# A change to a kernel

A Trainium2 kernel in raw Bass. Each change is traced through the code before it is run; then its result is given, and at the end why.

## The inputs

From the reference program:

~~~python
kernel_name = 'mk_seq_preln_d1_jaxref_r8_a2981b'
_drawn_inputs = setup_inputs
def setup_inputs(seed: int=0):
    np.random.seed(seed)
    _w = jnp.asarray
    def _L0_attn_setup():
        import jax, jax.numpy as jnp
        import numpy as np
        D_K, D_MODEL, NUM_HEADS = (64, 128, 16)
        def _xavier(key, shape):
            fan_in, fan_out = (shape[-2], shape[-1])
            limit = float(np.sqrt(6.0 / (fan_in + fan_out)))
            return jax.random.uniform(key, shape, jnp.float32, -limit, limit)
        key = jax.random.key(seed)
        kx, kq, kk, kv, ko = jax.random.split(key, 5)
        x = jax.random.normal(kx, (2, 256, D_MODEL), dtype=jnp.float32)
        w_q = _xavier(kq, (NUM_HEADS, D_MODEL, D_K))
        w_k = _xavier(kk, (NUM_HEADS, D_MODEL, D_K))
        w_v = _xavier(kv, (NUM_HEADS, D_MODEL, D_K))
        w_o = _xavier(ko, (NUM_HEADS * D_K, D_MODEL))
        return {'x': x, 'w_q': w_q, 'w_k': w_k, 'w_v': w_v, 'w_o': w_o}
    _L0_attn_in = _L0_attn_setup()
    def _L0_ffn_setup():
        import math
        import jax, jax.numpy as jnp
        import numpy as np
        B, S, D, F, E = (8, 256, 128, 512, 8)
        CAPACITY_FACTOR = 1.0
        key = jax.random.key(seed)
        k1, k2, k3, k4 = jax.random.split(key, 4)
        x = jax.random.normal(k1, (B, S, D), dtype=jnp.float32)
        Wr = jax.random.normal(k2, (D, E), dtype=jnp.float32) * (1.0 / math.sqrt(D))
        W1 = jax.random.normal(k3, (E, D, F), dtype=jnp.float32) * (1.0 / math.sqrt(D))
        W2 = jax.random.normal(k4, (E, F, D), dtype=jnp.float32) * (1.0 / math.sqrt(F))
        return {'x': x, 'Wr': Wr, 'W1': W1, 'W2': W2}
    _L0_ffn_in = _L0_ffn_setup()
    _d = {'L0_attn_x': _L0_attn_in['x'], 'L0_attn_w_q': _L0_attn_in['w_q'], 'L0_attn_w_k': _L0_attn_in['w_k'], 'L0_attn_w_v': _L0_attn_in['w_v'], 'L0_attn_w_o': _L0_attn_in['w_o'], 'L0_ffn_Wr': _L0_ffn_in['Wr'], 'L0_ffn_W1': _L0_ffn_in['W1'], 'L0_ffn_W2': _L0_ffn_in['W2']}
    _x0 = _d['L0_attn_x']
    _d['L0_attn_x'] = jax.random.normal(jax.random.fold_in(jax.random.key(seed), 1), (4, 1024, 128), dtype=_x0.dtype)
    del _x0
    return _d
def setup_inputs(seed=0):
    import zlib
    import numpy as np
    out = dict(_drawn_inputs(seed))
    spreads = {}
    factors = {}
    for name, (base, spread) in spreads.items():
        noise = np.random.default_rng([zlib.crc32(name.encode()), seed]).standard_normal(out[name].shape)
        drawn = base * np.exp(spread * noise) if base else spread * noise
        out[name] = jnp.asarray(drawn.astype(out[name].dtype))
    for name, factor in factors.items():
        out[name] = (out[name] * factor).astype(out[name].dtype)
    return out
~~~

## The kernel

This version passes the check below. Parts that the changes do not touch are left out, as marked.

~~~python
from contextlib import ExitStack
import concourse.bass as bass
from concourse import mybir
F32 = mybir.dt.float32
F32R = mybir.dt.float32r
I32 = mybir.dt.int32
U32 = mybir.dt.uint32
BF16 = mybir.dt.bfloat16
ALU = mybir.AluOpType
ACT = mybir.ActivationFunctionType
AX_X = mybir.AxisListType.X
P = 128
HALF = 512
EPS = 1e-5
OCTS = 4
def block_kernel(nc, x_in, w_q, w_k, w_v, w_o, w_r, w_1, w_2, out):
    B, S, D = x_in.shape
    H, _, DK = w_q.shape
    E, _, F = w_1.shape
    T = B * S
    TT = T // P
    QT = S // P
    KT = S // P
    HT = HALF // P
    PAIRS = B * H // 2
    HALVES = 2 * PAIRS
# ... lines 27 to 29 left out
    ST = CAP // P
# ... lines 31 to 40 left out
    W = 2 * D + 2
    slots_d = nc.dram_tensor("tokens_by_slot", (E * CAP, W), F32, kind="Internal").ap()
    out_rows = out.rearrange("b s d -> (b s) d")
    with ExitStack() as ctx:
        def sb(name, shape, dt=F32):
            return ctx.enter_context(nc.sbuf_tensor(name, shape, dt))
        def sem(name):
            return ctx.enter_context(nc.semaphore(name))
        x2 = sb("x2", [P, TT * D])
        ring = sb("ring", [P, KT * S])
        ident = sb("ident", [P, P])
        upper = sb("upper", [P, P], BF16)
        ones_b = sb("ones_b", [P, P], BF16)
        moments = sb("moments", [P, 2 * B, QT, 2])
        moment_parts = sb("moment_parts", [P, QT, 6])
        roots = sb("roots", [P, 2 * B, 3, QT])
        rows = [sb(f"rows{i}", [P, QT, W]) for i in range(2)]
        blank = sb("blank", [P, W])
        wr = sb("wr", [P, E])
        ex = sb("shifted_logits", [P, TT * E])[:, :].rearrange("p (t e) -> p t e", e=E)
        iota_e = sb("expert_no", [P, QT * E])[:, :].rearrange("p (t e) -> p t e", e=E)
        hot_b = sb("one_hot_b", [P, TT * E], BF16)
# ... lines 63 to 68 stand in the diff
            w1_sb = sb_later("w1", [P, E * F])
            w2_sb = sb_later("w2", [P, FC * E * D])
# ... lines 71 to 80 left out
        h2T = hT[:, 0:S]
        wst = [sb(f"wst{i}", [P, 6 * DK]) for i in range(2)]
        wo = [sb(f"wo{i}", [P, D]) for i in range(2)]
# ... lines 84 to 88 left out
        zr = [sb(f"zr{i}", [P, HALF]) for i in range(2)]
        zT = [sb(f"zT{i}", [P, HALF]) for i in range(2)]
        sums = sb("sums", [P, HALF])
        mxw = [sb(f"mxw{i}", [P, 2 * HT]) for i in range(2)]
        mxt = [sb(f"mxt{i}", [2 * HT, P], F32R) for i in range(2)]
        ones = sb("ones", [P, DK])
        XE = min(E, KT * S // (ST * W))
# ... lines 96 to 98 left out
        def P_tile(kt, p):
            at = (2 * kt + p) * HALF
            return ring[:, at:at + HALF]
        def P_both(kt):
            return ring[:, kt * S:(kt + 1) * S]
        ps_w = ctx.enter_context(nc.psum_tensor("ps_w", [P, 2 * S], F32))
        ps_m = [ctx.enter_context(nc.psum_tensor(f"ps_m{i}", [P, S], F32)) for i in range(2)]
        ps_s = [ps_w[:, i * HALF:(i + 1) * HALF] for i in range(3)]
        ps_z = ps_w[:, 3 * HALF:4 * HALF]
        ps_v = [[m[:, :] for m in ps_m], [ps_w[:, 0:S], ps_w[:, S:2 * S]]]
        lent_qk, lent_turn = ps_m[1][:, 0:HALF], ps_m[1][:, HALF:S]
        lent_out, lent_max = ps_m[0][:, 0:HALF], ps_m[0][:, HALF:S]
# ... lines 111 to 119 left out
        wo_loaded = [sem(f"wo_loaded{i}") for i in range(2)]
# ... lines 121 to 124 left out
        moments_ready = sem("moments_ready")
        root_ready = sem("root_ready")
# ... lines 127 to 144 left out
        maxed = sem("maxed")
# ... lines 146 to 152 left out
        sums_done = sem("sums_done")
        sums_copied = sem("sums_copied")
        z_copied = sem("z_copied")
        recip_done = sem("recip_done")
# ... lines 157 to 165 stand in the diff
        slots_cleared = sem("slots_cleared")
        w1_loaded = sem("w1_loaded")
        w2_loaded = sem("w2_loaded")
        h2_ready = sem("h2_ready")
        sum_copied = sem("sum_copied")
        h2_turned = sem("h2_turned")
        h2T_ready = sem("h2T_ready")
        logits_done = sem("logits_done")
        shifted = sem("shifted")
# ... lines 175 to 178 left out
        ranks_read = sem("ranks_read")
# ... lines 180 to 193 left out
        def h_tok(b):
# ... lines 195 to 205 stand in the diff
            return [ps_z, lent_out][e % 2][:, st * P:(st + 1) * P]
# ... lines 207 to 209 left out
        first_q = [ps_m[1][:, 0:HALF], ps_s[0]]
# ... lines 211 to 217 stand in the diff
            for j in range(PAIRS):
                pair(j, j % 2, j // HP)
        SPLIT_IN = {0: 0}
# ... lines 221 to 228 left out
        ROUTED = [(b, 0, QT) for b in range(B - 1)] + [(B - 1, g * HT, HT) for g in range(2)]
        def part_of(u):
            b, t0, nt = ROUTED[u]
            return slice(b * QT + t0, b * QT + t0 + nt)
# ... lines 233 to 238 left out
        def known(j, *which):
            return j in which
        @block.sync
        def _(sp):
# ... lines 243 to 315 left out
            def pair(j, par, b):
# ... lines 317 to 327 left out
                if not last:
                    if not known(j, 0):
                        sp.wait_ge(wo_done, 2 * j)
# ... lines 331 to 334 left out
            def store_residual(b):
# ... lines 336 to 342 stand in the diff
            load_tokens(3)
            sp.dma_start(wr[:, :], w_r).then_inc(wr_loaded, 16)
            in_order(sp, pair)
            sp.wait_ge(scores_ready, UNITS * HALVES)
# ... lines 347 to 362 left out
        def _(pool):
# ... lines 364 to 377 left out
            def then(ins):
                steps[0] += 1
                ins.then_inc(root_chain, 1)
                pool.wait_ge(root_chain, steps[0])
            def inverse_root(n):
                v, y, t = (roots[:, n, k, :] for k in range(3))
                pool.wait_ge(moments_ready, 2 * n + 2)
                then(pool.tensor_scalar(v, moments[:, n, :, 1], EPS, None, ALU.add))
                then(pool.tensor_scalar(y.bitcast(I32), v.bitcast(I32), -0.5, float(0x5F3759DF), ALU.mult, ALU.add))
                for step in range(3):
                    then(pool.tensor_tensor(t, y, y, ALU.mult))
                    then(pool.tensor_tensor(t, t, v, ALU.mult))
                    then(pool.tensor_scalar(t, t, -0.5, 1.5, ALU.mult, ALU.add))
                    if step < 2:
                        then(pool.tensor_tensor(y, y, t, ALU.mult))
                then(pool.tensor_tensor(y, y, t, ALU.mult))
                then(pool.tensor_tensor(t, moments[:, n, :, 0], y, ALU.mult))
                pool.tensor_scalar(t, t, -1.0, 0.0, ALU.mult, ALU.add).then_inc(root_ready, 1)
# ... lines 396 to 407 left out
            def number_rows(b):
                if b == 0:
                    pool.wait_ge(slots_cleared, 16 * (E * CAP // CLEARED))
                if b >= 2:
                    pool.wait_ge(scattered[b - 2], 16 * QT)
                pool.iota(rows[b % 2][:, :, W - 1].bitcast(I32), pattern=[[P, QT]], base=b * S,
                          channel_multiplier=1).then_inc(row_numbers, 1)
            def scatter(u, tiles):
                b, t0, nt = ROUTED[u]
# ... lines 417 to 422 stand in the diff
                        out=slots_d, in_=rows[b % 2][:, t, :], in_offset=None,
# ... lines 424 to 429 left out
            def split_low_tokens(b, g):
                pool.wait_ge(high_split, 2 * b + g + 1)
                c, at = slice(g * HALF, (g + 1) * HALF), b * S + g * HALF
                pool.tensor_tensor(h_low[:, c], hT[:, at:at + HALF], h_high[:, c].bitcast(F32),
                                   ALU.subtract).then_inc(low_split, 1)
            def add_up(j, h, kt):
# ... lines 436 to 440 left out
                else:
                    pool.wait_ge(summed, 7 * (2 * j + h) + kt - 1)
                    before = acc[h][:, :]
                pool.tensor_tensor(acc[h][:, :], before, P_both(kt), ALU.add).then_inc(summed, 1)
            def pair(j, par, b):
                for h in range(2):
# ... lines 447 to 453 stand in the diff
                        if early(j, 0) is not None and (h, kt) == (0, 5):
# ... lines 455 to 478 left out
        def _(act):
            def copy_hT(b, g):
                n = 2 * b + g
                act.wait_ge(h_turned, n + 1)
                act.activation(hT[:, n * HALF:(n + 1) * HALF], turn_bank(b, g),
                               ACT.Copy).then_inc(hT_ready, 1)
            for g in range(2):
                copy_hT(0, g)
            def copy_h2T(b, g):
# ... lines 488 to 497 stand in the diff
            def shares(u):
                act.wait_ge(shifted, u + 1)
# ... lines 500 to 506 stand in the diff
                                         bias=roots[:, n, 2, t:t + 1], scale=roots[:, n, 1, t:t + 1])
                ins.then_inc(done, 1)
# ... lines 509 to 512 left out
                normalise(b, b, g, lambda t: h_tok(b)[:, t, :], h_ready)
# ... lines 514 to 519 stand in the diff
                              blank[:, :].rearrange("p (o w) -> p o w", o=1).to_broadcast([P, CLEARED // P, W])
                              ).then_inc(slots_cleared, 16)
            def cast_first(done, bank, to, c):
                act.wait_ge(qk_done, done)
                for p, r in enumerate((slice(0, DK), slice(DK, P))):
                    act.activation(to[0][p][r, c], bank[r, :], ACT.Copy).then_inc(first_cast, 1)
            def cast_qk(j, par, use):
                s = use % 2
                bank = qk_bank(j, use)
# ... lines 529 to 548 left out
            def copy_max(j, h, bank):
                act.wait_ge(c_turned, 2 * j + h + 1)
                act.activation(mxt[h][:, :], bank[0:2 * HT, 0:P], ACT.Copy).then_inc(c_copied, 1)
            def copy_z(j, h):
                act.wait_ge(pv_done, 2 * (2 * j + h) + 2)
                if not known(j, 0):
                    act.wait_ge(z_ready, 2 * j + h - 1)
# ... lines 556 to 563 stand in the diff
                    if k == 0:
                        act.wait_ge(pv_done, 4 * j + oct - 1)
                    act.wait_ge(summed, 7 * (2 * j + h - 1) + max(kt, 1))
                act.wait_ge(scores_ready, 2 * UNITS * j + 8 * oct + k + 1)
                act.activation(P_tile(kt, p), ps_s[k % 3][:, :], ACT.Exp, scale=SCALE).then_inc(exp_done, 1)
            def pair(j, par, b):
                nxt = 1 - par
                last = known(j, LAST)
                for oct in range(OCTS):
                    if oct == 0 and not known(j, 0):
                        copy_z(j - 1, 1)
                    if oct == 1 and not known(j, 0):
# ... lines 576 to 582 stand in the diff
                    if known(j, 0) and oct == 0:
# ... lines 584 to 624 left out
            for g in range(2):
                act.activation(first_keys[:, g * HALF:(g + 1) * HALF], first_k[g], ACT.Copy).then_inc(first_copied, 1)
            copy_max(0, 0, lent_max)
            cast_first(4, first_q[1], queriesA, second_half)
            cast_qk(1, 1, 0)
# ... lines 630 to 650 stand in the diff
                if e >= 2:
                    act.wait_ge(up_done, FC * (e - 1))
                act.activation(xeT_high[e % 2][:, :], ps_t[e % 2], ACT.Copy).then_inc(xeT_split, 1)
# ... lines 654 to 665 left out
        def _(dve):
            dve.memset(ident[:, :], 1.0).then_inc(dve_consts, 1)
            dve.memset(upper[:, :], 1.0).then_inc(dve_consts, 1)
            dve.memset(ones[:, :], 1.0).then_inc(dve_consts, 1)
            dve.memset(ones_b[:, :], 1.0).then_inc(dve_consts, 1)
            steps = [0]
            def then(ins):
# ... lines 673 to 678 stand in the diff
                for t in range(g * HT, (g + 1) * HT):
                    i = b * QT + t
                    ins = dve.bn_stats(moment_parts[:, t, :], x2[:, i * D:(i + 1) * D])
                then(ins)
                for t in range(g * HT, (g + 1) * HT):
                    ins = dve.bn_aggr(moments[:, n, t, :], moment_parts[:, t, :])
                ins.then_inc(moments_ready, 1)
# ... lines 686 to 688 left out
            def inverse_root(n, c):
                v, y, t = (roots[:, n, k, c] for k in range(3))
                dve.wait_ge(moments_ready, 2 * n + -(-c.stop // HT))
# ... lines 692 to 700 stand in the diff
                                            roots[:, 0, 1, t:t + 1], ALU.subtract, ALU.mult)
                ins.then_inc(h_ready, 1)
# ... lines 703 to 709 left out
            dve.memset(blank[:, W - 1:W].bitcast(I32), T).then_inc(blank_ready, 1)
            def wide(a, nt):
                return a.rearrange("p (t o) -> p t o", o=1).to_broadcast([P, nt, E])
# ... lines 713 to 731 stand in the diff
                then(dve.tensor_reduce(first_e, marked, AX_X, ALU.min))
                dve.tensor_tensor(hot_of(u).rearrange("p (t e) -> p t e", e=E), marked, wide(first_e, nt),
                                  ALU.is_equal).then_inc(onehot_ready, 1)
# ... lines 735 to 739 left out
            def find_slots(u, bank):
                nt, t = ROUTED[u][2], part_of(u)
                made, kept, last_step = steps_of(u, bank)
                rank, past = (last_step[:, :, k] for k in range(2))
                first_e, slot = (cols[:, k, t] for k in (1, 2))
                dve.wait_ge(ranks_done, u + 1)
                then(dve.tensor_tensor(kept, made, hot_of(u).rearrange("p (t e) -> p t e", e=E), ALU.mult))
                then(dve.tensor_reduce(rank, kept, AX_X, ALU.add))
                dve.tensor_scalar(past, rank, float(CAP), float(E * CAP), ALU.is_ge, ALU.mult)
                then(dve.scalar_tensor_tensor(out=slot, in0=first_e, scalar=float(CAP), in1=rank,
                                              op0=ALU.mult, op1=ALU.add))
                dve.scalar_tensor_tensor(out=scatter_at[:, t], in0=past, scalar=float(E * CAP), in1=slot,
                                         op0=ALU.add, op1=ALU.add).then_inc(ranks_read, 1)
# ... lines 753 to 766 left out
            def low_first(cast, bank, high, rest, c):
                for p, r in enumerate((slice(0, DK), slice(DK, P))):
                    dve.wait_ge(first_cast, cast + p + 1)
                    dve.tensor_tensor(rest[p][r, c], bank[r, :], high[0][p][r, c].bitcast(F32),
                                      ALU.subtract).then_inc(first_low, 1)
            def reduce_max(v, h, qt, p, banks=0):
                dve.wait_ge(m_done[p], v + 1)
# ... lines 774 to 797 stand in the diff
                before = (j - 1) // HP
                for oct in range(OCTS):
# ... lines 800 to 805 left out
                    if oct == 0 and not first:
                        scale_z(j - 1, 0)
                    if oct == 2 and not first:
# ... lines 809 to 816 stand in the diff
                        low_qk(j + 1, 2 + oct)
                    if oct >= 2 and not known(j, LAST - 1, LAST):
                        low_qk(j + 2, oct - 2)
                    if oct in (1, 3) and not first:
# ... lines 821 to 827 stand in the diff
                    if routed(j, "d") is not None and oct == 0:
# ... lines 829 to 833 left out
                        reduce_max(v, h, qt, 0)
# ... lines 835 to 841 stand in the diff
                        first_moments(early(j, 1), oct // 2)
# ... lines 843 to 854 left out
            low_qk(1, 0)
# ... lines 856 to 898 stand in the diff
                if e < E - 1:
                    dve.wait_ge(down_done, e + 1)
                if e >= 2:
                    dve.wait_ge(stored[e % 2], 16 * ST * (e // 2))
                for n in range(ST):
                    if e == E - 1:
                        dve.wait_ge(last_down, n + 1)
                    dve.scalar_tensor_tensor(out=ye[e % 2][:, n * D:(n + 1) * D], in0=down_bank(e, n),
                                             scalar=xe(e)[:, n, 2 * D:2 * D + 1], in1=xe(e)[:, n, D:2 * D],
                                             op0=ALU.mult, op1=ALU.add).then_inc(ye_ready, 1)
# ... lines 909 to 918 left out
            for e in range(E):
                if e >= 2:
                    dve.wait_ge(down_done, e - 1)
                for c in range(0, FC, 2):
# ... lines 923 to 933 stand in the diff
# ... lines 934 to 938 left out
            def turn_h(b, g):
                pe.wait_ge(h_ready, 2 * b + g + 1)
                for i in range(HT):
                    mm = pe.transpose(turn_bank(b, g)[:, i * P:(i + 1) * P], h_tok(b)[:, HT * g + i, :], ident[:, :])
# ... lines 943 to 1016 left out
            def values(j, par, oct):
# ... lines 1018 to 1022 left out
                for i in range(4):
                    kt = 4 * (oct % 2) + i
                    pe.wait_ge(exp_done, 2 * UNITS * j + 8 * oct + 2 * i + 2)
                    for p in range(2):
                        mm = pe.matmul(ps_z[p * DK:(p + 1) * DK, :],
# ... lines 1028 to 1039 stand in the diff
                                   start=(by_pe == 0), stop=True)
                mm.then_inc(sums_done, 1)
            def project_out(j, par, h, bank):
                pe.wait_ge(wo_loaded[par], 16 * (j // 2) + 16)
                pe.wait_ge(z_ready, 2 * j + h + 1)
                for i in range(HT):
                    mm = pe.matmul(bank[:, i * P:(i + 1) * P], zT[h][:, i * P:(i + 1) * P], wo[par][:, :],
                                   start=True, stop=True)
                mm.then_inc(wo_done, 1)
# ... lines 1049 to 1064 stand in the diff
                pe.wait_ge(onehot_ready, u + 1)
                if u > 0:
                    pe.wait_ge(totals_ready, u)
                pe.matmul(bank[:, 0:nt * E], upper[:, :], hot_of(u), start=True, stop=False, skip_group_check=True)
                for t in range(nt - 1):
                    one = hot_of(u)[:, t * E:(t + 1) * E].rearrange("p (o e) -> p o e", o=1)
                    mm = pe.matmul(made[:, t + 1:nt, :], ones_b[:, :], one.to_broadcast([P, nt - 1 - t, E]),
                                   start=False, stop=(u == 0 and t == nt - 2), skip_group_check=True)
                for w in range(u):
                    mm = pe.matmul(made, ones_b[:, :], totals[:, w:w + 1, :].to_broadcast([P, nt, E]),
                                   start=False, stop=(w == u - 1), skip_group_check=True)
                mm.then_inc(ranks_done, 1)
            def pair(j, par, b):
# ... lines 1078 to 1080 left out
                for oct in range(OCTS):
# ... lines 1082 to 1084 left out
                    for k in range(3):
                        if k == 2 and (oct == 3 and not last or oct == 1 and not first):
                            pe.wait_ge(sums_copied, 2 * j + (oct - 1) // 2)
                        scores(j, par, oct, k)
                    if not last and oct < 2:
                        pe.wait_ge(maxed, all_out - 1)
                        project_qk(j + 1, nxt, 1 if first and oct == 0 else 2 + oct, next_b)
# ... lines 1092 to 1097 stand in the diff
                        pe.wait_ge(maxed, all_out)
# ... lines 1099 to 1105 left out
                        turn_h(*turn)
# ... lines 1107 to 1113 stand in the diff
                        turn_max(j, 1, lent_max)
# ... lines 1115 to 1149 left out
                            max_scores(v, nxt, 1, second)
# ... lines 1151 to 1157 stand in the diff
                    if oct == 2:
# ... lines 1159 to 1186 left out
            max_scores(5, 0, 1, 1)
# ... lines 1188 to 1210 stand in the diff
                pe.wait_ge(xe_loaded[e % XE], 16 * (e // XE + 1))
                if e >= 2:
                    pe.wait_ge(xeT_ready, e - 1)
                for i in range(ST):
                    mm = pe.transpose(ps_t[e % 2][:, i * P:(i + 1) * P], xe(e)[:, i, 0:D], ident[:, :])
                mm.then_inc(xe_turned, 1)
            def down(e):
                if e >= 2:
                    pe.wait_ge(ye_ready, ST * (e - 1))
                for i in range(2):
                    pe.wait_ge(relu_done[i], FC // 2 * (e + 1))
                for st in range(ST):
                    for c in range(FC):
                        mm = pe.matmul(down_bank(e, st),
                                       rT[e % 2][:, c * HALF + st * P:c * HALF + (st + 1) * P],
                                       w2_sb[:, (c * E + e) * D:(c * E + e + 1) * D], start=(c == 0), stop=(c == FC - 1))
                    if e == E - 1:
                        mm.then_inc(last_down, 1)
                if e < E - 1:
                    mm.then_inc(down_done, 1)
# ... lines 1231 to 1233 left out
            for e in range(E):
# ... lines 1235 to 1237 left out
                for c in range(FC):
# ... lines 1239 to 1242 left out
                    pe.matmul(ps_s[n % 2][:, :], w1_low[:, w], xeT_high[e % 2][:, :], start=True, stop=False)
# ... lines 1244 to 1251 stand in the diff
    import numpy as _np
# ... lines 1253 to 1266 left out
~~~

## The check

Each version is built for the chip and then run in the instruction-level simulator with its race detector on. The run must end, and the outputs must be finite and agree with the reference within bounds. A version can fail by a data race, a semaphore race, a deadlock, NaN or inf, wrong values, a read of memory that it has not written, or a refusal by the build. The simulator fills memory that was never written with NaN and refuses most reads of bytes that still belong to an earlier tile. The race detector takes semaphore waits and drains, with what follows from them, as order. Queue order serves between TensorE's matmuls and transposes, except in the row-tile case below; on another engine it does not order a compute instruction's write after an earlier compute instruction's read, whatever the distance. It also counts as data races, when nothing orders them, two engines on one PSUM bank and 32-partition quadrant, reads included; two matmuls from different row tiles of one tiling mode into one bank and quadrant; and two Pool instructions in which different Q7 cores both read or both write the same 16 partitions, the cores being counted from each operand's start partition. A wait on an engine's compute instruction covers its earlier compute instructions. Most reads of SBUF or PSUM bytes last written under another tensor's name are refused, padding included.

## Change 1, to the kernel above

~~~diff
--- before.py
+++ after.py
@@ -63,6 +63,7 @@
         totals = sb("totals", [P, B, E], BF16)
         cols = sb("routing_columns", [P, 4, TT])
         scatter_at = sb("scatter_at", [P, TT], I32)
+        end_scale = sb("end_scale", [P, 2, HT, 2])
         with ExitStack() as later:
             def sb_later(name, shape, dt=F32):
                 return later.enter_context(nc.sbuf_tensor(name, shape, dt))
@@ -157,9 +158,13 @@
         z_ready = sem("z_ready")
         wo_done = sem("wo_done")
         wo_added = sem("wo_added")
-        last_scaled = sem("last_scaled")
-        last_out = sem("last_out")
-        last_added = sem("last_added")
+        sums_turned = sem("sums_turned")
+        end_inverse = sem("end_inverse")
+        end_out = sem("end_out")
+        end_added = sem("end_added")
+        end_centred = sem("end_centred")
+        end_turned = sem("end_turned")
+        end_copied = sem("end_copied")
         last_down = sem("last_down")
         blank_ready = sem("blank_ready")
         row_numbers = sem("row_numbers")
@@ -195,11 +200,12 @@
             return rows[0][:, :, (b % 2) * D:(b % 2 + 1) * D]
         def turn_bank(b, g):
             return ps_s[g] if b == 0 else lent_turn
-        def turn2_bank(b, g):
-            return ps_s[g] if b == B - 1 else lent_turn
         def sums_bank(j, h):
             return lent_qk if (j, h) == (LAST, 0) else ps_s[2]
-        last_banks = [lent_out, lent_max, ps_s[1], ps_s[0]]
+        end_heads = [lent_max, lent_turn]
+        end_sums = [lent_qk, ps_z]
+        end_turns = [[lent_qk, lent_max], [lent_qk, ps_s[0]]]
+        end_steps = [lent_out, ps_s[1]]
         def down_bank(e, st):
             if e == E - 1:
                 return [lent_out, lent_max, ps_s[2], lent_turn][st][:, 0:P]
@@ -211,7 +217,7 @@
         first_keys = ring[:, 0:S]
         first_rest_k, first_rest_q = (a[:, :].bitcast(F32R) for a in acc)
         block = ctx.enter_context(nc.Block())
-        LAST_BY_PE = 4
+        LAST_BY_PE = 2
         CLEAR_FROM, CLEARED = 3, 2 * P
         LAST = PAIRS - 1
         def in_order(engine, pair):
@@ -336,7 +342,7 @@
                 if b < B - 1:
                     sp.wait_ge(wo_added, 2 * HP * (b + 1))
                 else:
-                    sp.wait_ge(last_added, 4)
+                    sp.wait_ge(end_added, QT)
                 sp.dma_start(out_t[b], x2[:, b * S:(b + 1) * S].rearrange("p (n d) -> p n d", d=D)
                              ).then_inc(residual_stored, 16)
             place_first()
@@ -417,6 +423,7 @@
                 pool.wait_ge(row_numbers, b + 1)
                 pool.wait_ge(index_ready, u + 1)
                 pool.wait_ge(sum_copied, 2 * b + (t0 + nt) // HT)
+                pool.wait_ge(h2_ready, 2 * b + (t0 + nt) // HT)
                 for t in tiles:
                     i = b * QT + t
                     pool.indirect_dma_start(
@@ -447,7 +454,7 @@
                     for kt in range(1, KT - LAST_BY_PE if known(j, LAST) and h == 1 else KT):
                         if (h, kt) == (0, 4) and not known(j, LAST - 1, LAST):
                             split_low_weights(j + 2, par)
-                        if j in SPLIT_IN and kt == 5:
+                        if j in SPLIT_IN and kt == (3 if known(j, 0) and h == 1 else 5):
                             split_low_tokens(SPLIT_IN[j], h)
                         if early(j, 1) is not None and (h, kt) == (1, 1):
                             inverse_root(early(j, 1))
@@ -488,10 +495,12 @@
                 if b > 0:
                     act.wait_ge(logits_done, b)
                 act.wait_ge(h2_turned, 2 * b + g + 1)
-                act.activation(h2T[:, g * HALF:(g + 1) * HALF], turn2_bank(b, g),
-                               ACT.Copy).then_inc(h2T_ready, 1)
+                act.activation(h2T[:, g * HALF:(g + 1) * HALF], lent_turn, ACT.Copy).then_inc(h2T_ready, 1)
             def copy_sums(b, g):
-                act.wait_ge(h2_ready, 2 * b + g + 1)
+                if b < B - 1:
+                    act.wait_ge(h2_ready, 2 * b + g + 1)
+                else:
+                    act.wait_ge(end_added, (g + 1) * HT)
                 at = b * S + g * HALF
                 act.activation(rows[b % 2][:, g * QT // 2:(g + 1) * QT // 2, D:2 * D],
                                x2[:, at:at + HALF].rearrange("p (t d) -> p t d", d=D), ACT.Copy).then_inc(sum_copied, 1)
@@ -500,7 +509,7 @@
                 e = ex[:, part_of(u), :]
                 act.activation(e, e, ACT.Exp).then_inc(route_exp, 1)
             def normalise(n, b, g, tile, done):
-                act.wait_ge(root_ready, n + g if n == 2 * B - 1 else n)
+                act.wait_ge(root_ready, n)
                 for t in range(g * HT, (g + 1) * HT):
                     i = b * QT + t
                     ins = act.activation(tile(t), x2[:, i * D:(i + 1) * D], ACT.Identity,
@@ -514,6 +523,18 @@
             def second_norm(b, g):
                 act.wait_ge(row_numbers, b + 1)
                 normalise(B + b, b, g, lambda t: rows[b % 2][:, t, 0:D], h2_ready)
+            def end_copy(h, k):
+                at = (2 * h + k) * 2 * P
+                act.wait_ge(end_turned, 2 * h + k + 1)
+                act.activation(h2T[:, at:at + 2 * P], end_turns[h][k][:, 0:2 * P], ACT.Copy).then_inc(end_copied, 1)
+            def end_norm(h):
+                n, b = 2 * B - 1, B - 1
+                act.wait_ge(root_ready, n + h)
+                act.wait_ge(end_turned, 2 * h + 2)
+                for t in range(h * HT, (h + 1) * HT):
+                    ins = act.activation(rows[b % 2][:, t, 0:D], rows[b % 2][:, t, 0:D], ACT.Copy,
+                                         scale=roots[:, n, 1, t:t + 1])
+                ins.then_inc(h2_ready, 1)
             def clear_slots(n):
                 act.wait_ge(blank_ready, 2)
                 act.dma_start(slots_d[n * CLEARED:(n + 1) * CLEARED, :].rearrange("(p n) w -> p n w", p=P),
@@ -556,8 +577,11 @@
                 act.activation(zr[h][:, :], ps_z[:, :], ACT.Copy).then_inc(z_copied, 1)
             def copy_sums_out(j, h):
                 act.wait_ge(sums_done, 2 * j + h + 1)
-                act.wait_ge(z_ready, 2 * j + h)
-                act.activation(sums[:, :], ps_s[2][:, :], ACT.Copy).then_inc(sums_copied, 1)
+                if (j, h) == (LAST, 1):
+                    act.wait_ge(sums_turned, 1)
+                else:
+                    act.wait_ge(z_ready, 2 * j + h)
+                act.activation(sums[:, :], sums_bank(j, h), ACT.Copy).then_inc(sums_copied, 1)
             def unit(j, oct, k):
                 h, kt, p = oct // 2, 4 * (oct % 2) + k // 2, k % 2
                 if p == 0 and not (known(j, 0) and h == 0):
@@ -576,7 +600,7 @@
                         copy_sums_out(j - 1, 1)
                     if oct == 2:
                         copy_z(j, 0)
-                    if oct == 3 and not last:
+                    if oct == 3:
                         copy_sums_out(j, 0)
                     for k in range(3):
                         unit(j, oct, k)
@@ -630,21 +654,25 @@
             copy_v(0, 0, 0, ps_s[2])
             copy_v(0, 0, 1, ps_z)
             in_order(act, pair)
+            act.wait_ge(logits_done, B - 1)
+            end_copy(0, 0)
+            end_copy(0, 1)
             copy_z(LAST, 1)
+            copy_sums(B - 1, 0)
+            end_norm(0)
+            shares(B - 1)
+            copy_sums_out(LAST, 1)
             def split_high_w1(experts):
                 act.wait_ge(w1_loaded, 16)
                 for e in experts:
                     piece = slice(e * F, (e + 1) * F)
                     act.activation(w1_high[:, piece], w1_sb[:, piece], ACT.Copy).then_inc(w1_split, 1)
-            second_norm(B - 1, 0)
-            copy_h2T(B - 1, 0)
-            copy_sums(B - 1, 0)
             split_high_w1(range(E // 2))
-            second_norm(B - 1, 1)
-            shares(B - 1)
-            copy_h2T(B - 1, 1)
+            end_copy(1, 0)
+            end_copy(1, 1)
             copy_sums(B - 1, 1)
             shares(B)
+            end_norm(1)
             split_high_w1(range(E // 2, E))
             def high_tokens(e):
                 act.wait_ge(xe_turned, e + 1)
@@ -673,6 +701,10 @@
                 steps[0] += 1
                 ins.then_inc(chain, 1)
                 dve.wait_ge(chain, steps[0])
+            def newton(v, y, t):
+                then(dve.scalar_tensor_tensor(out=t, in0=y, scalar=-0.5, in1=y, op0=ALU.mult, op1=ALU.mult))
+                then(dve.tensor_tensor(t, t, v, ALU.mult))
+                return dve.scalar_tensor_tensor(out=y, in0=t, scalar=1.5, in1=y, op0=ALU.add, op1=ALU.mult)
             def find_moments(n, b, g):
                 if n > 0:
                     dve.wait_ge(moments_ready, 2 * n + g)
@@ -692,9 +724,7 @@
                 then(dve.tensor_scalar(v, moments[:, n, c, 1], EPS, None, ALU.add))
                 then(dve.tensor_scalar(y.bitcast(I32), v.bitcast(I32), -0.5, float(0x5F3759DF), ALU.mult, ALU.add))
                 for _ in range(3):
-                    then(dve.scalar_tensor_tensor(out=t, in0=y, scalar=-0.5, in1=y, op0=ALU.mult, op1=ALU.mult))
-                    then(dve.tensor_tensor(t, t, v, ALU.mult))
-                    then(dve.scalar_tensor_tensor(out=y, in0=t, scalar=1.5, in1=y, op0=ALU.add, op1=ALU.mult))
+                    then(newton(v, y, t))
             def first_norm(g):
                 for t in range(g * HT, (g + 1) * HT):
                     ins = dve.tensor_scalar(h_tok(0)[:, t, :], x2[:, t * D:(t + 1) * D], moments[:, 0, t, 0:1],
@@ -713,19 +743,17 @@
             def second_moments(b, g):
                 dve.wait_ge(wo_added, 2 * HP * (b + 1))
                 find_moments(B + b, b, g)
-            def last_root(g):
-                n, c = 2 * B - 1, slice(g * HT, (g + 1) * HT)
-                inverse_root(n, c)
-                dve.scalar_tensor_tensor(out=roots[:, n, 2, c], in0=moments[:, n, c, 0], scalar=-1.0,
-                                         in1=roots[:, n, 1, c], op0=ALU.mult, op1=ALU.mult).then_inc(root_ready, 1)
             def choose(u, bank):
+                ended = u >= B - 1
                 nt, t = ROUTED[u][2], part_of(u)
                 made, same, marked = steps_of(u, bank)
                 top, first_e = (cols[:, k, t] for k in range(2))
                 dve.wait_ge(logits_done, u + 1)
                 dve.wait_ge(consts, 3)
                 then(dve.tensor_reduce(top, made, AX_X, ALU.max))
-                dve.tensor_tensor(ex[:, t, :], made, wide(top, nt), ALU.subtract).then_inc(shifted, 1)
+                ins = dve.tensor_tensor(ex[:, t, :], made, wide(top, nt), ALU.subtract)
+                if not ended:
+                    ins.then_inc(shifted, 1)
                 then(dve.tensor_tensor(same, made, wide(top, nt), ALU.is_equal))
                 then(dve.scalar_tensor_tensor(out=marked, in0=same, scalar=-float(E), in1=iota_e[:, 0:nt, :],
                                               op0=ALU.mult, op1=ALU.add))
@@ -774,24 +802,69 @@
                 dve.tensor_reduce(mxw[h][:, p * HT + qt:p * HT + qt + 1], ps_v[banks][p], AX_X, ALU.max).then_inc(maxed, 1)
             def recip(j, h, quarter):
                 c = slice(quarter * P, (quarter + 1) * P)
-                if known(j, LAST):
-                    dve.wait_ge(sums_done, 2 * j + h + 1)
-                    at = sums_bank(j, h)[:, c]
-                    dve.reciprocal(at, at).then_inc(recip_done, 1)
-                else:
-                    dve.wait_ge(sums_copied, 2 * j + h + 1)
-                    dve.reciprocal(sums[:, c], sums[:, c]).then_inc(recip_done, 1)
+                dve.wait_ge(sums_copied, 2 * j + h + 1)
+                dve.reciprocal(sums[:, c], sums[:, c]).then_inc(recip_done, 1)
             def scale_z(j, h):
                 dve.wait_ge(recip_done, 4 * (2 * j + h) + 4)
                 dve.wait_ge(z_copied, 2 * j + h + 1)
                 if not known(j, 0):
                     dve.wait_ge(wo_done, 2 * j + h - 1)
-                by = sums_bank(j, h) if known(j, LAST) else sums
-                dve.tensor_tensor(zT[h][:, :], by[:, :], zr[h][:, :], ALU.mult).then_inc(z_ready, 1)
+                dve.tensor_tensor(zT[h][:, :], sums[:, :], zr[h][:, :], ALU.mult).then_inc(z_ready, 1)
             def add_out(j, h, b, bank):
                 dve.wait_ge(wo_done, 2 * j + h + 1)
                 at = x2[:, b * S + h * HALF:b * S + (h + 1) * HALF]
                 dve.tensor_tensor(at, bank, at, ALU.add).then_inc(wo_added, 1)
+            def end_half(h):
+                n, b = 2 * B - 1, B - 1
+                dve.wait_ge(sums_turned, h + 1)
+                dve.wait_ge(row_numbers, B)
+                turned = end_sums[h].rearrange("p (t k c) -> p t k c", t=HT, k=2)[:, :, :, 0]
+                dve.reciprocal(end_scale[:, h, :, :], turned).then_inc(end_inverse, 1)
+                dve.wait_ge(end_inverse, h + 1)
+                def x_tile(t):
+                    i = b * QT + t
+                    return x2[:, i * D:(i + 1) * D]
+                for k in range(2):
+                    tiles = range(h * HT + 2 * k, h * HT + 2 * k + 2)
+                    for t in tiles:
+                        dve.wait_ge(end_out, t + 1)
+                        c = slice((t - h * HT) * P, (t - h * HT + 1) * P)
+                        ins = dve.scalar_tensor_tensor(out=x_tile(t), in0=end_heads[0][:, c],
+                                                       scalar=end_scale[:, h, t - h * HT, 0:1], in1=x_tile(t),
+                                                       op0=ALU.mult, op1=ALU.add)
+                    then(ins)
+                    for t in tiles:
+                        c = slice((t - h * HT) * P, (t - h * HT + 1) * P)
+                        dve.scalar_tensor_tensor(out=x_tile(t), in0=end_heads[1][:, c],
+                                                 scalar=end_scale[:, h, t - h * HT, 1:2], in1=x_tile(t),
+                                                 op0=ALU.mult, op1=ALU.add).then_inc(end_added, 1)
+                    for t in tiles:
+                        dve.wait_ge(end_added, t + 1)
+                        ins = dve.bn_stats(moment_parts[:, t, :], x_tile(t))
+                    then(ins)
+                    for t in tiles:
+                        ins = dve.bn_aggr(moments[:, n, t, :], moment_parts[:, t, :])
+                    then(ins)
+                    for t in tiles:
+                        dve.tensor_scalar(rows[b % 2][:, t, 0:D], x_tile(t), moments[:, n, t, 0:1], None,
+                                          ALU.subtract).then_inc(end_centred, 1)
+            def end_root(h):
+                n, c = 2 * B - 1, slice(h * HT, (h + 1) * HT)
+                v, y, t = (roots[:, n, k, c] for k in range(3))
+                then(dve.tensor_scalar(v, moments[:, n, c, 1], EPS, None, ALU.add))
+                then(dve.tensor_scalar(y.bitcast(I32), v.bitcast(I32), -0.5, float(0x5F3759DF), ALU.mult, ALU.add))
+                then(newton(v, y, t))
+                then(newton(v, y, t))
+            def end_root_done(h):
+                n, c = 2 * B - 1, slice(h * HT, (h + 1) * HT)
+                v, y, t = (roots[:, n, k, c] for k in range(3))
+                newton(v, y, t).then_inc(root_ready, 1)
+            def end_shift(u):
+                t = part_of(u)
+                dve.wait_ge(root_ready, 2 * B - 1 + u - (B - 1))
+                e = ex[:, t, :]
+                rstd = roots[:, 2 * B - 1, 1, ROUTED[u][1]:ROUTED[u][1] + HT]
+                dve.tensor_tensor(e, e, wide(rstd, HT), ALU.mult).then_inc(shifted, 1)
             def pair(j, par, b):
                 nxt = 1 - par
                 first, last = known(j, 0), known(j, LAST)
@@ -809,8 +882,10 @@
                         scale_z(j - 1, 1)
                     if oct == 1 and not first:
                         recip(j - 1, 1, 0)
-                    if oct == 3:
+                    if oct == 3 and not last:
                         recip(j, 0, 0)
+                    if last and oct == 3:
+                        end_half(0)
                     if first and oct == 0:
                         low_qk(1, 1)
                     if oct < 2 and not last:
@@ -821,7 +896,7 @@
                         add_out(j - 1, oct // 2, before, lent_out)
                     if oct == 1 and not first:
                         recip(j - 1, 1, 1)
-                    if oct == 3:
+                    if oct == 3 and not last:
                         recip(j, 0, 1)
                     if routed(j, "c") is not None and oct == 2:
                         choose(routed(j, "c"), lent_turn)
@@ -835,7 +910,7 @@
                     if oct == 1 and not first:
                         recip(j - 1, 1, 2)
                         recip(j - 1, 1, 3)
-                    if oct == 3:
+                    if oct == 3 and not last:
                         recip(j, 0, 2)
                         recip(j, 0, 3)
                     if early(j, 1) is not None and oct in (0, 2):
@@ -856,43 +931,19 @@
             for p in (1, 0):
                 reduce_max(4, 1, 0, p)
             in_order(dve, pair)
-            scale_z(LAST, 0)
-            add_out(LAST, 0, B - 1, lent_max)
-            dve.wait_ge(wo_added, 2 * PAIRS - 1)
-            find_moments(2 * B - 1, B - 1, 0)
-            last_root(0)
-            def scale_last(quarter):
-                c = slice(quarter * P, (quarter + 1) * P)
-                recip(LAST, 1, quarter)
-                dve.wait_ge(recip_done, 4 * (HALVES - 1) + quarter + 1)
-                if quarter == 0:
-                    dve.wait_ge(z_copied, HALVES)
-                    dve.wait_ge(wo_done, HALVES - 2)
-                dve.tensor_tensor(zT[1][:, c], ps_s[2][:, c], zr[1][:, c], ALU.mult).then_inc(last_scaled, 1)
-            def add_last(quarter):
-                at = x2[:, T - HALF + quarter * P:T - HALF + (quarter + 1) * P]
-                dve.wait_ge(last_out, quarter + 1)
-                dve.tensor_tensor(at, last_banks[quarter][:, 0:P], at, ALU.add).then_inc(last_added, 1)
-                dve.wait_ge(last_added, quarter + 1)
-                return dve.bn_stats(moment_parts[:, HT + quarter, :], at)
-            scale_last(0)
-            scale_last(1)
-            add_last(0)
-            scale_last(2)
-            add_last(1)
-            scale_last(3)
-            add_last(2)
-            then(add_last(3))
-            for t in range(HT, QT):
-                ins = dve.bn_aggr(moments[:, 2 * B - 1, t, :], moment_parts[:, t, :])
-            ins.then_inc(moments_ready, 1)
-            last_root(1)
-            choose(B - 1, lent_turn)
+            end_root(0)
+            end_root_done(0)
+            choose(B - 1, end_steps[0])
+            end_shift(B - 1)
             add_totals(B - 1)
-            find_slots(B - 1, lent_turn)
+            find_slots(B - 1, end_steps[0])
             find_shares(B - 1)
-            choose(B, lent_qk)
-            find_slots(B, lent_qk)
+            end_half(1)
+            end_root(1)
+            choose(B, end_steps[1])
+            end_root_done(1)
+            end_shift(B)
+            find_slots(B, end_steps[1])
             find_shares(B)
             ps_t = [lent_qk, lent_turn]
             def finish(e):
@@ -923,11 +974,14 @@
                     dve.wait_ge(up_done, e * FC + c + 1)
                     dve.tensor_scalar(rT[e % 2][:, c * HALF:(c + 1) * HALF], ps_s[0][:, :], 0.0, None,
                                       ALU.max).then_inc(relu_done[0], 1)
-                    if c == 0 and e >= 2:
+                    if c == 0 and 2 <= e < E - 1:
                         finish(e - 2)
+                    if c == 0 and e == E - 1:
+                        finish(E - 2)
                 if e + 1 < E:
                     low_tokens(e + 1)
-            finish(E - 2)
+                if e == E - 2:
+                    finish(E - 3)
             finish(E - 1)
         @block.tensor
         def _(pe):
@@ -1028,12 +1082,13 @@
                                        V[par][:, kt * P + p * DK:kt * P + (p + 1) * DK], P_tile(kt, p),
                                        start=(kt == 0), stop=(kt == KT - 1))
                 mm.then_inc(pv_done, 1)
+            def sums_by_pe(j, h, by_pe):
+                for kt in range(KT - by_pe, KT):
+                    for p in range(2):
+                        pe.matmul(sums_bank(j, h)[p * DK:(p + 1) * DK, :], ones[:, :], P_tile(kt, p),
+                                  start=(kt == KT - by_pe), stop=False)
             def softmax_sums(j, h, by_pe=0):
                 bank = sums_bank(j, h)
-                for kt in range(KT - by_pe, KT):
-                    for p in range(2):
-                        pe.matmul(bank[p * DK:(p + 1) * DK, :], ones[:, :], P_tile(kt, p),
-                                  start=(kt == KT - by_pe), stop=False)
                 pe.wait_ge(summed, 7 * (2 * j + h) + 7 - by_pe)
                 for p in range(2):
                     mm = pe.matmul(bank[p * DK:(p + 1) * DK, :], ones[:, :], acc[h][:, p * HALF:(p + 1) * HALF],
@@ -1049,16 +1104,44 @@
             def turn_h2(b, g):
                 pe.wait_ge(h2_ready, 2 * b + g + 1)
                 for i in range(HT):
-                    mm = pe.transpose(turn2_bank(b, g)[:, i * P:(i + 1) * P], rows[b % 2][:, HT * g + i, 0:D], ident[:, :])
+                    mm = pe.transpose(lent_turn[:, i * P:(i + 1) * P], rows[b % 2][:, HT * g + i, 0:D], ident[:, :])
                 mm.then_inc(h2_turned, 1)
-            def make_logits(u, bank):
+            def make_logits(u, bank, tiles):
                 b, t0, nt = ROUTED[u]
                 pe.wait_ge(wr_loaded, 16)
-                pe.wait_ge(h2T_ready, 2 * b + (t0 + nt) // HT)
-                for t in range(nt):
+                if b < B - 1:
+                    pe.wait_ge(h2T_ready, 2 * b + 2)
+                else:
+                    pe.wait_ge(end_copied, (t0 + tiles[-1]) // 2 + 1)
+                for t in tiles:
                     mm = pe.matmul(bank[:, t * E:(t + 1) * E], h2T[:, (t0 + t) * P:(t0 + t + 1) * P], wr[:, :],
                                    start=True, stop=True)
-                mm.then_inc(logits_done, 1)
+                if tiles[-1] == nt - 1:
+                    mm.then_inc(logits_done, 1)
+            def end_turn_sums(h):
+                pe.wait_ge(sums_copied, 2 * LAST + h + 1)
+                if h == 1:
+                    pe.wait_ge(z_copied, HALVES)
+                for i in range(HT):
+                    mm = pe.transpose(end_sums[h][:, i * P:(i + 1) * P], sums[:, i * P:(i + 1) * P], ident[:, :])
+                mm.then_inc(sums_turned, 1)
+            def end_project(h, tiles):
+                pe.wait_ge(wo_loaded[1], 16 * (LAST // 2) + 16)
+                pe.wait_ge(z_copied, 2 * LAST + h + 1)
+                for i in tiles:
+                    for p in range(2):
+                        r = slice(p * DK, (p + 1) * DK)
+                        mm = pe.matmul(end_heads[p][:, i * P:(i + 1) * P], zr[h][r, i * P:(i + 1) * P], wo[1][r, :],
+                                       start=True, stop=True)
+                    mm.then_inc(end_out, 1)
+            def end_turn(h, k):
+                pe.wait_ge(end_centred, h * HT + 2 * k + 2)
+                if h == 1 and k == 0:
+                    pe.wait_ge(end_copied, 1)
+                for i in range(2):
+                    mm = pe.transpose(end_turns[h][k][:, i * P:(i + 1) * P],
+                                      rows[(B - 1) % 2][:, h * HT + 2 * k + i, 0:D], ident[:, :])
+                mm.then_inc(end_turned, 1)
             def count_ranks(u, bank):
                 nt = ROUTED[u][2]
                 made = steps_of(u, bank)[0]
@@ -1092,6 +1175,12 @@
                     if oct >= 2 and not known(j, LAST - 1, LAST):
                         pe.wait_ge(maxed, all_out - 1)
                         project_qk(j + 2, par, oct - 2, second_b)
+                    if last and oct == 3:
+                        end_turn_sums(0)
+                        end_project(0, range(HT))
+                    if c is not None and oct == 2:
+                        pe.wait_ge(maxed, all_out - 1)
+                        make_logits(c, lent_turn, range(0, HT))
                     scores(j, par, oct, 3)
                     scores(j, par, oct, 4)
                     if not (last and oct >= 2):
@@ -1107,7 +1196,7 @@
                     if c is not None and oct < 2:
                         turn_h2(c, oct)
                     if c is not None and oct == 2:
-                        make_logits(c, lent_turn)
+                        make_logits(c, lent_turn, range(HT, QT))
                     if routed(j, "d") is not None and oct == 0:
                         count_ranks(routed(j, "d"), lent_turn)
                     if oct == 1:
@@ -1151,7 +1240,8 @@
                     if visits:
                         visit(v, 0)
                     if last and oct == 3:
-                        project_out(LAST, 1, 0, lent_max)
+                        end_turn(0, 0)
+                        end_turn(0, 1)
                     values(j, par, oct)
                     if oct == 0 and not first:
                         softmax_sums(j - 1, 1)
@@ -1188,23 +1278,19 @@
             pe.wait_ge(v_copied, 2)
             pe.wait_ge(first_low, 4)
             in_order(pe, pair)
+            pe.wait_ge(wo_added, 2 * LAST)
+            make_logits(B - 1, end_steps[0], range(HT))
+            sums_by_pe(LAST, 1, LAST_BY_PE)
+            count_ranks(B - 1, end_steps[0])
             softmax_sums(LAST, 1, LAST_BY_PE)
-            def project_last(quarter):
-                c = slice(quarter * P, (quarter + 1) * P)
-                pe.wait_ge(wo_added, 2 * PAIRS - 1)
-                pe.wait_ge(last_scaled, quarter + 1)
-                pe.matmul(last_banks[quarter][:, 0:P], zT[1][:, c], wo[1][:, :], start=True,
-                          stop=True).then_inc(last_out, 1)
-            turn_h2(B - 1, 0)
-            project_last(0)
-            make_logits(B - 1, lent_turn)
-            for quarter in range(1, 4):
-                project_last(quarter)
-            pe.wait_ge(last_added, 3)
-            turn_h2(B - 1, 1)
-            count_ranks(B - 1, lent_turn)
-            make_logits(B, lent_qk)
-            count_ranks(B, lent_qk)
+            pe.wait_ge(end_copied, 2)
+            end_project(1, range(2))
+            end_turn_sums(1)
+            end_project(1, range(2, HT))
+            for k in range(2):
+                end_turn(1, k)
+                make_logits(B, end_steps[1], range(2 * k, 2 * k + 2))
+            count_ranks(B, end_steps[1])
             spin(40)
             ps_t = [lent_qk, lent_turn]
             def turn_tokens(e):
@@ -1244,8 +1330,10 @@
                     pe.matmul(ps_s[n % 2][:, :], w1_high[:, w], xeT_low[e % 2][:, :], start=False, stop=False)
                     pe.matmul(ps_s[n % 2][:, :], w1_high[:, w], xeT_high[e % 2][:, :], start=False,
                               stop=True).then_inc(up_done, 1)
-                if e >= 1:
+                if 1 <= e < E - 1:
                     down(e - 1)
+                if e == E - 2:
+                    down(E - 2)
             down(E - 1)
 _INS = ["L0_attn_x", "L0_attn_w_q", "L0_attn_w_k", "L0_attn_w_v", "L0_attn_w_o", "L0_ffn_Wr", "L0_ffn_W1", "L0_ffn_W2"]
 def kernel(**inputs):
~~~

### Trace

1. Hunks in diff order.
 - `end_scale` [P,2,4,2] fp32, 64 bytes a partition.
 - New semaphores `sums_turned`, `end_inverse`, `end_out`, `end_added`, `end_centred`, `end_turned`, `end_copied`; `last_*` removed, except `last_down`.
 - Banks: `end_heads` = lent_max, lent_turn; `end_sums` = lent_qk, ps_z; `end_turns`; `end_steps` = lent_out, ps_s[1]. `LAST_BY_PE` goes from 4 to 2.
 - SP waits `end_added`; Pool scatter adds an `h2_ready` wait; one `split_low_tokens` call moves.
 - ACT: `copy_sums`, `normalise`, `end_copy`, `end_norm`, `copy_sums_out`, and a new tail order.
 - DVE: `newton`, `choose` without `shifted` at the end, `recip` and `scale_z` simplified, `end_half`, `end_root`, `end_shift`; `finish` reordered.
 - PE: `sums_by_pe`, split `make_logits`, `end_turn_sums`, `end_project`, `end_turn`; `down` reordered.

2. Constants: B=4, S=1024, H=16, PAIRS=32, LAST=31, HT=4, QT=8, E=8. Two 2 KiB banks make each `ps_m`: lent_out and lent_max are the two banks of `ps_m[0]`, lent_qk and lent_turn those of `ps_m[1]`. `ps_w` gives ps_s[0..2] and ps_z, one bank each.

3. Do the pair sums still add up? Pool runs `range(1, KT - 2)`, which is kt 1 to 5, five increments. PE waits `summed, 7*63 + 7 - 2`, also five, and `sums_by_pe` takes kt 6 and 7 with start at kt 6. The two p outputs lie in separate quadrants. `values` at oct 3 has already waited for the last exp, so ps_s[2] is free. The count closes.

4. Are `sums` and lent_qk safe for half 0? ACT at oct 3 waits `sums_done` 63 and `z_ready` 62, the latter being `scale_z(30, 1)`, the last reader of `sums`. PE then waits `sums_copied` 63 before transposing into lent_qk, which ACT has finished reading. For half 1, ACT waits `sums_turned` 1, so PE has read the old `sums`. PE waits `sums_copied` 64. Removed `z_ready` increment 63 has no printed waiter left. It closes.

5. Does the DVE see the earlier x2 additions? `add_out(30, 0)` precedes `end_half(0)` on DVE, and `dve.wait_ge(end_inverse, h + 1)` waits on a DVE instruction, covering all earlier ones. Between the two head additions `then(ins)` waits; `bn_stats` waits `end_added, t + 1`; `bn_aggr` and the subtraction also follow chain waits. SBUF order closes.

6. Are the row tiles legal? `zr[h][r, ...]` starts at partition 0 for p=0, output lent_max, and at 64 for p=1, output lent_turn. Each bank gets one row tile from this code, so two row tiles do not meet in one bank here.

7. Now the readers of those banks against their writer. PE runs, for i = 0..3:
 `mm = pe.matmul(end_heads[p][:, i * P:(i + 1) * P], ...)` and `mm.then_inc(end_out, 1)`.
 One bank holds 512 fp32, so the four 128-column tiles share lent_max, and the four for p=1 share lent_turn. All 128 partitions are written.
 DVE in `end_half(0)`, k=0, t=0: `dve.wait_ge(end_out, t + 1)` is a wait for 1, then `in0=end_heads[0][:, c]` reads columns 0:128 of lent_max. PE's tile 1 writes columns 128:256 of that bank, with only `end_out` 2 as its completion signal.

8. Could some other wait order them? Before this read DVE waits `sums_turned` 1, which PE posts before `end_project` starts; `row_numbers` 4, a Pool increment; and `end_inverse` 1, its own. None follows tiles 1 to 3. In the other direction PE has no wait between tiles; its waits on `wo_loaded` and `z_copied` precede the loop. So DVE's read of tile 0 is unordered with PE's writes of tiles 1, 2 and 3 in the same bank and all four quadrants. Trip t=1 waits 2 and is still unordered with tiles 2 and 3. The next reads, of lent_turn for t=0 and 1, follow a wait for 2 only, with the same gap. At t=3 the wait is 4 and the issue disappears.

9. The Trainium skill's PSUM page says collisions go by bank and 32-partition quadrant, disjoint columns included, and raise `PSUM_COLLISION`. Disjoint columns therefore do not save step 7. The passing code used one bank per quarter in `last_banks`, and still uses four banks in `down_bank(E - 1)` for its per-tile `last_down` waits.

10. Half 1: `end_project(1, range(2))`, then `end_turn_sums(1)`, then tiles 6 and 7. DVE waits `sums_turned` 2, which covers tiles 4 and 5 through PE completion, but not 6 and 7. Reading lent_max for t=4 meets PE's write of tile 6 with no order. The same fault again.

11. Does anything stop before this? PE needs `sums_copied` 63 and `z_copied` 63, issued by ACT at oct 3 and oct 2, whose inputs PE issued in earlier octs. Pool's `row_numbers` 4 does not, on the printed lines, need `end_turn`; the call site is left out. `end_turn(0, 0)` waits `end_centred` 2, `end_turn(0, 1)` waits 4; the latter overwrites lent_max after all DVE reads. No cycle shows.

12. Routing tail: `end_copied` 2 precedes the first tail logits; `root_ready` reaches 7 and 8, matching `n + h` and `end_shift`. Logits from centred rows are scaled by rstd afterwards, so the values agree. `h2_ready` ends at 8, which the added scatter wait accepts.

13. Expert tail: `finish` runs 0..4 for e=2..6, then 5, then 6 at e=7, then 7. `down` runs 0..5 in the loop, 6 also at e=6, then 7. `down(6)` waits `ye_ready` 20, supplied by `finish(4)`. Counts hold.

14. Forecast: the numerics and the counts look sound, and no deadlock appears. The per-tile `end_out` waits leave DVE reading a bank that TensorE may still be writing, first in half 0 and again in half 1. Absence of an ordering wait holds on every schedule, so a data race is the expected first failure.

Verdict before the run: it fails with a data race (chance of passing: 14 in 100).

### Result

The version failed with a data race.

~~~text
PsumBankConflict: PSUM bank conflict (core 0): DVE READ(ps_m0) and the earlier PE WRITE(ps_m0) both use PSUM bank 5, partitions 0-31, and nothing orders them: the earlier instruction is PE instruction #5270 and engine DVE is only synchronized with PE instructions through #5265.
Prior Instruction I-18928 :  PE Matmult out=[dt.float32@ps_m0_set+896:[[1024, 128], [1, 128]]] in=[dt.float32@wo1_set:[[128, 64], [1, 128]], dt.float32@zr0_set+384:[[512, 64], [1, 128]]] start_tensor_calc=True stop_tensor_calc=True tile_size=(64, 128) tile_position=(0, 0) 
Current Instruction I-10247 : DVE TensorScalarPtr wait:S[end_out]>=1 out=[dt.float32@x2_set+3072:[[4096, 128], [1, 128]]] in=[dt.float32@ps_m0_set+512:[[1024, 128], [1, 128]], dt.float32@end_scale_set:[[16, 128], [1, 1]], dt.float32@x2_set+3072:[[4096, 128], [1, 128]]] op0=AluOpType.mult reverse0=False op1=AluOpType.add reverse1=False apply_transpose=False is_tensor_scalar_addr=False is_scalar_tensor_tensor=True is_tensor_tensor_scan=False negate_second_output=False 
~~~

## Trying a fix

Steps 7 and 8 found this fault, and step 10 its twin. The message's PE write at `ps_m0_set+896` is tile 3 (512 + 3*128); the DVE read at `+512` is tile 0, waiting `end_out` 1. Every half needs its final `end_out` count first.

~~~diff
--- before.py
+++ after.py
@@ -828,5 +828,5 @@
                     tiles = range(h * HT + 2 * k, h * HT + 2 * k + 2)
                     for t in tiles:
-                        dve.wait_ge(end_out, t + 1)
+                        dve.wait_ge(end_out, (h + 1) * HT)
                         c = slice((t - h * HT) * P, (t - h * HT + 1) * P)
                         ins = dve.scalar_tensor_tensor(out=x_tile(t), in0=end_heads[0][:, c],
~~~

DVE now waits for `end_out` 4 and 8, so every head matmul of a half has left both banks before the first read. PE posts these counts without needing that half's `end_added` or `end_centred`, so no cycle arises. PE overwrites the banks in half 1 only behind `end_copied` 2, which follows the half 0 reads. The remaining risk is a fault in the reordered routing or expert tail, which the first run never reached. Chance of passing: 76 in 100.

The patched version passed the check.

The pass confirms the diagnosis, and the later tail raised no fault; the patched version was not run on a chip. The patch cures the fault and adds no order beyond what these banks need while PE does not wait between tiles. It gives up DVE's early start on finished tiles inside each half. "Every half needs its final `end_out` count first" is too wide: later tiles in another bank would also do, and so would a PE wait for DVE's reads before each later tile. The one changed line serves both halves.

## Why change 1 failed

The deciding rule comes from the message and the Trainium skill's PSUM page: TensorE's write and VectorE's read need an order between them whenever they share a bank and quadrant. Before the change, half 0 had it from `project_out`, which posts `wo_done` once, after its four matmuls, and half 1 from separate banks. On a chip the failing version could be harmed too: the page records error 1004 and wrong data for a VectorE read that collides with a TensorE write (not run).

The trace in hindsight. The forecast was right, and by the true cause; steps 7 and 8 decided it, and they hold. Step 10's second fault is the same fault in half 1, and the patched version orders it with the same line, by waiting for `end_out` 8. Step 13 took ST as 4, though `CAP` is on a left-out line; `down_bank`'s four entries support it. Step 11 left the `number_rows` call site open. The first result shows that the run reached `end_half(0)`, so that call did not block it; the later tail was tested by the patched version's pass.

To carry over. When a change signals per tile so that VectorE can start early, check whether later TensorE tiles go to the same PSUM bank and quadrants; disjoint columns do not separate them, so VectorE's wait must cover the last write to that bank and those quadrants, or TensorE must wait for the read before it writes there again, or the later tiles need another bank or other quadrants.
